# A change to a kernel

A Trainium2 kernel in raw Bass. Each change is traced through the code before it is run; then its result is given, and at the end why.

## The inputs

From the reference program:

~~~python
kernel_name = 'mk_recurrent_d2_jaxref_r8_273d60'
~~~

The reference program's inputs, by name, type and shape:

~~~text
L0_attn_x: float32 [2, 1024, 128]
L0_attn_w_qkv: float32 [128, 3072]
L0_attn_b_qkv: float32 [3072]
L0_attn_w_out: float32 [1024, 128]
L0_attn_b_out: float32 [128]
L0_ffn_router_w: float32 [128, 16]
L0_ffn_router_bias: float32 [16]
L0_ffn_expert_gate_w: float32 [15, 128, 64]
L0_ffn_expert_up_w: float32 [15, 128, 64]
L0_ffn_expert_down_w: float32 [15, 64, 128]
L0_ffn_conv_w: float32 [64, 128, 3]
L0_ffn_shared_up_w: float32 [128, 64]
L0_ffn_shared_down_w: float32 [64, 128]
L1_attn_gamma: float32 [128]
L1_attn_w_qkv: float32 [128, 3072]
L1_attn_w_out: float32 [1024, 128]
L1_ffn_w1_w: float32 [512, 128]
L1_ffn_w1_s: float32 [512]
L1_ffn_w2_w: float32 [512, 128]
L1_ffn_w2_s: float32 [512]
L1_ffn_h1_w: float32 [512, 512]
L1_ffn_h1_s: float32 [512]
L1_ffn_h2_w: float32 [512, 512]
L1_ffn_h2_s: float32 [512]
L1_ffn_w3_w: float32 [128, 512]
L1_ffn_w3_s: float32 [128]
~~~

## The kernel

This version passes the check below. Parts that the changes do not touch are left out, as marked.

~~~python
import math
from contextlib import ExitStack
import concourse.bass as bass
from concourse import mybir
F32 = mybir.dt.float32
F32R = mybir.dt.float32r
ACT = mybir.ActivationFunctionType
ALU = mybir.AluOpType
AX_X = mybir.AxisListType.X
P = 128
SEQS, LEN = 2, 1024
TOKENS = SEQS * LEN
CH = 512
CHUNKS = TOKENS // CH
# ... lines 15 to 19 left out
TT = CH // P
EXPERTS = 16
EPAIRS = EXPERTS // 2
HALO = 2
# ... lines 24 to 34 left out
KB = 1024
W_QK = 2 * P
W_V = W_QK + P
class Place:
    def __init__(self, nc, ctx, tag=""):
        self.nc, self.ctx, self.tag = nc, ctx, tag
    def sb(self, name, shape, dt=F32):
        return self.ctx.enter_context(self.nc.sbuf_tensor(self.tag + name, shape, dt))
    def ps(self, name, shape):
        return self.ctx.enter_context(self.nc.psum_tensor(self.tag + name, shape, F32))
    def sem(self, name):
        return self.ctx.enter_context(self.nc.semaphore(self.tag + name))
# ... lines 47 to 51 left out
        self.nc, self.at, self.tag = nc, -(-start // 32) * 32, tag
    def sb(self, name, shape, dt=F32):
        t = self.nc.alloc_sbuf_tensor_at(self.tag + name, shape, dt, offset=self.at)
        self.at += -(-4 * math.prod(shape[1:]) // 32) * 32
        return t
class Const:
    pass
def tile(t):
    return slice(t * P, t * P + P)
# ... lines 61 to 74 left out
def first_norm(nc, c, a, x, xn, eps, weights_t, moe_raw, moe_w, sel_raw, sel, w, room, at, banks,
# ... lines 76 to 80 left out
    rb = room.sb("rb", [P, TT, EXPERTS])
# ... lines 82 to 95 left out
    centred, squares = (room.sb(n, [P, SEQS, CH]) for n in ("cen", "sq"))
    norm, inverse = (room.sb(n, [P, 2, TT]) for n in ("norm", "inv"))
    less = room.sb("less", [P, P])
    s_x = [at.sem(f"s_x{i}") for i in range(CHUNKS)]
    s_ident, s_cols, s_wq, s_wo, s_mask, s_bq, s_bk, s_bv, s_pos, s_l, s_raw = (
        at.sem(n) for n in ("s_ident", "s_cols", "s_wq", "s_wo0", "s_mask0", "s_bq", "s_bk", "s_bv", "s_pos", "s_l", "s_raw"))
    s_wkv = [at.sem(f"s_wkv{i}") for i in range(2)]
    s_fill, s_mean, s_cen, s_sq, s_var, s_sd, s_rs, s_spread, s_cur, s_less = (
        at.sem(n + "0") for n in ("s_fill", "s_mean", "s_cen", "s_sq", "s_var", "s_sd", "s_rs", "s_spread", "s_cur", "s_less"))
    s_logits, s_lg, s_whi, s_parts, s_route, s_rex, s_turn, s_wt, s_pad = (
        at.sem(n) for n in ("s_logits", "s_lg", "s_whi0", "s_parts", "s_route", "s_rex", "s_turn", "s_wt", "s_pad"))
# ... lines 107 to 120 left out
    TILES = (slice(0, 1), slice(1, TT))
    bank = [banks[:, n, :] for n in (6, 7)]
# ... lines 123 to 127 left out
    def sync(sp):
# ... lines 129 to 149 left out
        sp.dma_start(rb[:, :, :], a["rb"].rearrange("p (t n) -> p t n", t=TT)).then_inc(s_l, 16)
# ... lines 151 to 159 left out
    def tensor_var(pe, p, to):
        pe.wait_ge(s_sq, p + 1)
        for t in range(TT):
            mm = pe.matmul(to[:, t:t + 1], squares[:, p % 2, tile(t)], c.mean[:, 0:1], start=True, stop=True)
        mm.then_inc(s_var, 1)
    def tensor_spread(pe, p, to):
        for t in range(TT):
            mm = pe.transpose(to[:, tile(t)], inverse[:, p % 2, t:t + 1].to_broadcast([P, P]), c.ident[:, :])
        mm.then_inc(s_spread, 1)
    def tensor_first_mean(pe, p):
        pe.wait_ge(s_x[p], 16)
        for seq in range(SEQS):
            mm = pe.matmul(piece(two_banks[p], p)[:, seq, :], c.mean[:, :], piece(firsts(x), p)[:, seq, :],
                           start=True, stop=True)
        mm.then_inc(s_mean, 1)
    def tensor_first_var(pe, p):
        pe.wait_ge(s_sq, p + 1)
        for seq in range(SEQS):
            for t in range(TT)[TILES[p]]:
                mm = pe.matmul(two_banks[p][:, seq, t:t + 1], squares[:, seq, tile(t)], c.mean[:, 0:1],
                               start=True, stop=True)
        mm.then_inc(s_var, 1)
    def tensor_first_spread(pe, p):
        pe.wait_ge(s_rs, p + 1)
        for seq in range(SEQS):
            for t in range(TT)[TILES[p]]:
                mm = pe.transpose(two_banks[p][:, seq, tile(t)], inverse[:, seq, t:t + 1].to_broadcast([P, P]),
                                  c.ident[:, :])
        mm.then_inc(s_spread, 1)
    def tensor_awake(pe, times):
        for _ in range(times):
            pe.matmul(banks[:, 0, 0:P], c.mean[:, :], c.mean[:, :], start=True, stop=True)
# ... lines 192 to 200 left out
    def tensor_logits(pe, of):
        for t in of:
            first = HALO + t % TT * P
            mm = pe.matmul(bank[0][:, t * EXPERTS:(t + 1) * EXPERTS], xn[:, t // TT, first:first + P], rw[:, :],
# ... lines 205 to 209 left out
    def tensor(pe, i):
# ... lines 211 to 221 left out
        elif i == VAR:
            for p in (2, 3):
                tensor_var(pe, p, bank[0][:, p % 2 * TT:p % 2 * TT + TT])
        elif i in SPREAD:
            pe.wait_ge(s_rs, 3)
# ... lines 227 to 231 left out
        else:
            pe.wait_ge(s_route, ROUTE["lo"])
            k = TURNED[i]
            for t in range(TT):
                mm = pe.transpose(bank[0][:, tile(t)], cm[:, k * TT + t, :], c.ident[:, :])
            mm.then_inc(s_turn, 1)
    def bank_free(pe, i):
# ... lines 239 to 241 left out
        elif i == VAR:
            pe.wait_ge(s_sd, 3)
        elif i in SPREAD:
# ... lines 245 to 247 left out
        elif i in TURNED:
            pe.wait_ge(s_wt, TURNED[i] + 1)
    def scalar_square(act, p):
        act.wait_ge(s_mean, p + 1)
        act.wait_ge(s_cur, 2)
        act.activation(squares[:, p % 2, :], bank[p % 2], ACT.Square).then_inc(s_sq, 1)
        act.activation(centred[:, p % 2, :], bank[p % 2], ACT.Copy).then_inc(s_cen, 1)
    def scalar_table(act):
        act.activation(c.idle[:, :], eps[:, :], ACT.Exp)
    def scalar_begin(act):
        load_queries(act, a, w, s_bq)
        act.wait_ge(s_fill, 1)
        act.activation(norm[:, 0, 0:1], eps[:, :], ACT.Sqrt)
        scalar_first_square(act, 0)
        scalar_first_root(act, 0)
    def scalar_first_square(act, p):
        act.wait_ge(s_cen, p + 1)
        act.activation(piece(squares, p), piece(centred, p), ACT.Square).then_inc(s_sq, 1)
    def scalar_first_root(act, p):
        act.wait_ge(s_var, p + 1)
        act.activation(norm[:, :, TILES[p]], two_banks[p][:, :, TILES[p]], ACT.Sqrt, bias=eps[:, :]).then_inc(s_sd, 1)
    def scalar(act, i):
# ... lines 270 to 272 left out
        elif i == VAR:
            act.wait_ge(s_var, CHUNKS)
            act.activation(norm[:, :, :].rearrange("r p t -> r (p t)"), bank[0][:, 0:2 * TT], ACT.Sqrt, bias=eps[:, :])\
               .then_inc(s_sd, 1)
# ... lines 277 to 279 left out
        elif i in TURNED:
# ... lines 281 to 283 left out
    def vector_norm(dve, p):
        dve.wait_ge(s_spread, p + 1)
        dve.wait_ge(s_cen, p + 1)
        dve.tensor_tensor(xn[:, ORDER[p], HALO:], centred[:, p % 2, :], bank[0], ALU.mult).then_inc(s_cur, 1)
    def vector_first_centre(dve, p):
        dve.wait_ge(s_mean, p + 1)
        dve.tensor_tensor(piece(centred, p), piece(firsts(x), p), piece(two_banks[p], p), ALU.subtract).then_inc(s_cen, 1)
# ... lines 291 to 294 left out
    def vector_inverse(dve, p):
        dve.wait_ge(s_sd, p + 1)
        dve.reciprocal(inverse[:, :, TILES[p]], norm[:, :, TILES[p]]).then_inc(s_rs, 1)
    def vector_first_norm(dve, p):
        dve.wait_ge(s_spread, p + 1)
        dve.tensor_tensor(piece(firsts(xn)[:, :, HALO:], p), piece(centred, p), piece(two_banks[p], p), ALU.mult)\
           .then_inc(s_cur, 1)
    def vector_end(dve, i):
        if i == VAR:
            dve.wait_ge(s_sd, 3)
            dve.reciprocal(inverse[:, :, :], norm[:, :, :]).then_inc(s_rs, 1)
        elif i in SPREAD:
            vector_norm(dve, SPREAD[i])
        elif i == LOGITS:
            dve.wait_ge(s_logits, 1)
            dve.tensor_tensor(lg[:, :, :], bank[0][:, 0:ALL * EXPERTS].rearrange("r (k t n) -> r k (t n)", k=CHUNKS, n=EXPERTS),
                              rb[:, :, :].rearrange("p t n -> p (t n)").unsqueeze(1).to_broadcast([P, CHUNKS, TT * EXPERTS]),
# ... lines 312 to 316 left out
    def vector(dve, i):
# ... lines 318 to 322 left out
        elif i == LOGITS + 2:
# ... lines 324 to 329 left out
            dve.tensor_tensor(pr[:, :, E], ex[:, :, :], wide(rsm), ALU.mult).then_inc(s_route, 1)
# ... lines 331 to 337 left out
        elif i == LOGITS + 6:
            dve.wait_ge(s_route, ROUTE["two_eps"])
            dve.reciprocal(rtwo[:, :], two_eps[:, :]).then_inc(s_route, 1)
            dve.scalar_tensor_tensor(out=wt[:, :, :], in0=rep[:, :, E], scalar=0.0, in1=pr[:, :, E], op0=ALU.is_lt,
                                     op1=ALU.mult).then_inc(s_route, 1)
            dve.wait_ge(s_route, ROUTE["wt"])
            dve.tensor_tensor(cw[:, :, :], wt[:, :, :], wide(rtwo), ALU.mult).then_inc(s_route, 1)
# ... lines 345 to 367 left out
    def gpsimd_begin(pool):
        pool.memset(c.mean[:, :], 1.0 / P)
        pool.memset(eps[:, :], LN_EPS).then_inc(s_fill, 1)
        pool.memset(c.ones[:, :], 1.0)
        pool.memset(xn[:, 0, 0:HALO], 0.0)
        pool.memset(xn[:, HALVES, 0:HALO], 0.0)
# ... lines 374 to 379 left out
        pool.tensor_tensor(less[:, :], c.ident[:, :], c.mean[:, :], ALU.subtract).then_inc(s_less, 1)
    def gpsimd(pool, i):
        if i == 0:
            pool.wait_ge(s_cur, 2)
            pool.tensor_copy(xn[:, 1:CHUNKS:HALVES, 0:HALO], xn[:, 0:CHUNKS:HALVES, CH:CH + HALO])
# ... lines 385 to 409 left out
def head_attention(nc, c, xn, w, f, room, at, banks, s_oc):
# ... lines 411 to 418 left out
    QU = HEADS // UNIT
    UNITS = 3 * QU
# ... lines 421 to 435 left out
    s_bvh = at.sem("s_bvh")
# ... lines 437 to 442 left out
    s_same = at.sem("s_same")
    s_pj, s_q, s_k, s_vo, s_kb = (at.sem(n) for n in ("s_pj", "s_q", "s_k", "s_vo", "s_kb"))
    s_wvhi, s_wvlo, s_xvhi, s_xvlo, s_vst = (at.sem(n) for n in ("s_wvhi", "s_wvlo", "s_xvhi", "s_xvlo", "s_vst"))
    s_vt = [at.sem(f"s_vt{i}") for i in range(2)]
    s_score, s_mul, s_red, s_wide, s_o = (at.sem(n) for n in ("s_score", "s_mul", "s_red", "s_wide", "s_o"))
    s_top, s_sub, s_ex, s_sum, s_rec, s_prob, s_pt, s_ptc, s_y, s_yc = (
        at.sem(n) for n in ("s_top", "s_sub", "s_ex", "s_sum", "s_rec", "s_prob", "s_pt", "s_ptc", "s_y", "s_yc"))
# ... lines 450 to 453 left out
    def tokens_of(b):
        at_token = HALO + b % TT * BLK
        return xn[:, b // TT:CHUNKS:HALVES, at_token:at_token + BLK]
# ... lines 457 to 462 left out
    def wait_tokens(engine, b):
        engine.wait_ge(f.s_cur, 1 if b == 0 else 2 if b < TT else CHUNKS)
    def wait_heads(engine):
        for sem in f.s_wkv:
            engine.wait_ge(sem, 16)
# ... lines 468 to 471 left out
    FIRST, EACH = 2 * QU, UNITS // 2
    def units(i, of):
        all_units = [divmod(FIRST + i * EACH + u, UNITS) for u in of]
        return [(b, u) for b, u in all_units if b < BLOCKS]
    def tensor_project(pe, b, u):
        n = b * UNITS + u
        if u == 0 and b in (0, 1, TT):
# ... lines 479 to 569 left out
    def tensor_begin(pe):
        for u in range(FIRST):
# ... lines 572 to 620 left out
    def vector_same(dve, i, half):
# ... lines 622 to 624 left out
        dve.tensor_tensor(sm[half][:, :, :, :], scores, own_token.to_broadcast([P, SEQS, GROUPS // 2, HD]), ALU.mult)\
# ... lines 626 to 639 left out
    def vector_begin(dve):
        for u in range(FIRST):
# ... lines 642 to 676 left out
    def vector_last(dve):
# ... lines 678 to 687 left out
        dve.tensor_tensor(over_rows(prob[n % 2]), ex[n % 2][:, :, :, :], over_heads(rtotal[n % 2]), ALU.mult)\
# ... lines 689 to 730 left out
    def scalar_exp(act, n):
        act.wait_ge(s_sub, n + 1)
        act.activation(ex[n % 2][:, :, :, :], ex[n % 2][:, :, :, :], ACT.Exp, scale=SCALE).then_inc(s_ex, 1)
# ... lines 734 to 771 left out
    def gpsimd_wide(pool, n, r):
# ... lines 773 to 775 left out
        for seq in range(SEQS):
            t = pt[:, seq, r, :, :].rearrange("r h t -> r t h")
            d = pool.tensor_tensor(wide[r][:, seq, :, :, :],
                                   t.unsqueeze(3).to_broadcast([P, G // 2, HEADS, GROUPS]),
                                   own[:, :].unsqueeze(1).unsqueeze(1).to_broadcast([P, G // 2, HEADS, GROUPS]), ALU.mult)
# ... lines 781 to 803 left out
        pool.wait_ge(f.s_bk, 16 * 2 * SEQS)
        for j in range(QU):
            gpsimd_keys(pool, 0, j)
        gpsimd_tokens(pool, 0)
        pool.wait_ge(s_wvhi, 1)
        pool.tensor_tensor(w.wkv_lo[:, :, HD:P], w.wkv[:, :, HD:P], w.wv_hi[:, :, :].bitcast(F32), ALU.subtract).then_inc(s_wvlo, 1)
        pool.wait_ge(s_same, 1)
    def gpsimd(pool, i):
        n = i - 1
        if i >= 2:
            gpsimd_wide(pool, i - 2, 0)
        if 0 <= n:
            pool.wait_ge(s_top, n + 1)
            pool.tensor_tensor(ex[n % 2][:, :, :, :], sc[n % 2][:, :, :, :], over_heads(top[n % 2]), ALU.subtract)\
                .then_inc(s_sub, 1)
        if i >= 2:
            gpsimd_wide(pool, i - 2, 1)
        if 0 <= n:
            if n >= 2:
                pool.wait_ge(s_pt, n - 1)
            pool.wait_ge(s_rec, n + 1)
            pool.tensor_tensor(over_rows(prob[n % 2]), ex[n % 2][:, :, :, :], over_heads(rtotal[n % 2]), ALU.mult)\
                .then_inc(s_prob, 1)
        if i % 2 and i // 2 + 1 < BLOCKS:
            gpsimd_tokens(pool, i // 2 + 1)
        if i % 2 == 0 and i // 2 + 1 < BLOCKS:
            for j in range(QU):
                gpsimd_keys(pool, i // 2 + 1, j)
        f.gpsimd(pool, i)
    s.sync, s.scalar_begin = sync, scalar_begin
    s.tensor_begin, s.tensor, s.tensor_scores = tensor_begin, tensor, tensor_scores
    s.vector_begin, s.vector, s.vector_last = vector_begin, vector, vector_last
    s.scalar = scalar
    s.gpsimd_begin, s.gpsimd = gpsimd_begin, gpsimd
    s.tensor_outs, s.tensor_turn, s.tensor_y, s.gpsimd_wide = tensor_outs, tensor_turn, tensor_y, gpsimd_wide
    s.scalar_exp, s.scalar_out, s.scalar_turned, s.scalar_y = scalar_exp, scalar_out, scalar_turned, scalar_y
    s.s_mul, s.s_ptc, s.s_oc, s.s_yc = s_mul, s_ptc, s_oc, s_yc
    return s
def experts(nc, c, f, head, x, xn, xr, xr_hi, xr_lo, eps, weights_t, moe_w, sel, at, only, keep):
    s = Const()
    banks = at.banks(*((n, [P, CH]) for n in ("g_ps0", "u_ps0", "g_ps1", "u_ps1", "w_ps0", "w_ps1", "y_ps", "n_ps")))
    g_ps, u_ps, w_ps = ([banks[i][:, :] for i in of] for of in ((0, 2), (1, 3), (4, 5)))
    y_ps, n_ps = (t[:, :] for t in banks[6:])
    x_hi, x_lo = ([only.sb(f"xm_{part}{i}", [P, HALO + CH], F32R) for i in range(2)] for part in ("hi", "lo"))
    sg, su = ([only.sb(f"{n}{i}", [P, CH]) for i in range(2)] for n in ("sg", "su"))
    RING = 4
    h = [only.sb(f"h{i}", [P, CH]) for i in range(RING)]
# ... lines 851 to 873 stand in the diff
            return 0, ()
        return n // EPAIRS - 1, NORMS[slice(*NORMS_AT[n % EPAIRS])] if n % EPAIRS else ()
    def parts(n):
        return n // EPAIRS - 2 if n % EPAIRS == 0 and n >= 2 * EPAIRS else None
    def gates(kn):
        return (n_ps, n_ps) if kn < LAST else (gate[:, :], new[:, :])
    def means(kn):
        return n_ps if kn < CHUNKS - 1 else y_ps
    def scalar_root_table(act):
        act.activation(idle[:, :], eps[:, :], ACT.Sqrt)
    def hi_lo(w, e):
        return [t[:, tile(e)] for t in moe_w[w]]
    now = slice(HALO, HALO + CH)
    def tensor_norm(pe, kn, name):
        if name == "mean":
            pe.wait_ge(s_new, kn + 1)
            pe.matmul(means(kn), c.mean[:, :], x[:, kn, :], start=True, stop=True).then_inc(s_mean, 1)
        elif name == "var":
            pe.wait_ge(s_sq, kn + 1)
            for t in range(TT):
                mm = pe.matmul(n_ps[:, t:t + 1], squares[:, tile(t)], c.mean[:, 0:1], start=True, stop=True)
            mm.then_inc(s_var, 1)
        elif name == "spread":
            pe.wait_ge(s_rs, kn + 1)
            for t in range(TT):
# ... lines 899 to 911 stand in the diff
            mm.then_inc(s_rspread, 1)
    def scalar_norm(act, kn, name):
        if name == "gate":
            if kn == 0:
                act.wait_ge(head.s_yc, head.TURNS)
            elif kn < LAST:
                act.wait_ge(s_xr, kn)
            if kn == LAST:
                act.wait_ge(s_y, ALL)
            else:
                act.wait_ge(s_sum, kn + 1)
            act.activation(gates(kn)[0], y_ps if kn == LAST else res[:, :], ACT.Silu).then_inc(s_gate, 1)
        elif name == "sq":
            act.wait_ge(s_cen, kn + 1)
            act.activation(squares[:, :], centred[:, :], ACT.Square).then_inc(s_sq, 1)
# ... lines 927 to 938 stand in the diff
    def vector_norm(dve, kn, name):
        if name == "sum":
            dve.wait_ge(s_y, (kn + 1) * EPAIRS)
            dve.wait_ge(s_own, kn + 1)
            dve.tensor_tensor(res[:, :], own[:, :], y_ps, ALU.add).then_inc(s_sum, 1)
        elif name == "gated":
            dve.wait_ge(s_gate, kn + 1)
            dve.scalar_tensor_tensor(out=gates(kn)[1], in0=c.y[:, kn * CH:kn * CH + CH], scalar=c.cols[:, 0:1],
                                     in1=gates(kn)[0], op0=ALU.add, op1=ALU.mult).then_inc(s_gated, 1)
        elif name == "new":
            dve.wait_ge(s_gated, kn + 1)
            dve.tensor_tensor(x[:, kn, :], x[:, kn, :], gates(kn)[1], ALU.add).then_inc(s_new, 1)
        elif name == "cen":
            dve.wait_ge(s_mean, kn + 1)
# ... lines 953 to 964 stand in the diff
            dve.reciprocal(rinverse[:, :], rclip[:, :]).then_inc(s_rrs, 1)
        elif name == "xr":
            dve.wait_ge(s_gcol, 1)
            dve.wait_ge(s_rspread, kn + 1)
            dve.scalar_tensor_tensor(out=xr[:, kn, :], in0=xn[:, kn, now], scalar=gcol[:, :], in1=n_ps,
                                     op0=ALU.mult, op1=ALU.mult).then_inc(s_xr, 1)
        elif name == "xr_lo":
            dve.wait_ge(s_xrhi, kn + 1)
            dve.tensor_tensor(xr_lo[:, kn, :], xr[:, kn, :], xr_hi[:, kn, :].bitcast(F32), ALU.subtract)\
               .then_inc(s_xrlo, 1)
    def tensor_gates(pe, n):
        def product(to, w, e, k, cut, first, last):
            hi, lo = hi_lo(w, e)
            pe.matmul(to, hi, x_hi[k % 2][:, cut], start=first, stop=False)
            pe.matmul(to, lo, x_hi[k % 2][:, cut], start=False, stop=False)
            return pe.matmul(to, hi, x_lo[k % 2][:, cut], start=False, stop=last)
        k, e = n // EPAIRS, n % EPAIRS
        if e == 0:
            pe.wait_ge(s_xlo, k + 1)
        if n == 0:
            pe.wait_ge(f.s_parts, f.PARTS)
        if n == 1:
            pe.wait_ge(head.s_mul, 2 * head.TURNS)
        if n >= 2:
            pe.wait_ge(s_sg, n - 1)
        mm = product(g_ps[n % 2], "wg", e, k, now, True, e < EPAIRS - 1)
        if e == EPAIRS - 1:
            product(g_ps[n % 2], "wc", 0, k, slice(0, CH), False, False)
            mm = product(g_ps[n % 2], "wc", 1, k, slice(1, 1 + CH), False, True)
        mm.then_inc(s_g, 1)
        if n >= 2:
            pe.wait_ge(s_su, n - 1)
        product(u_ps[n % 2], "wu", e, k, now, True, True).then_inc(s_u, 1)
    def tensor_weights(pe, n):
        k, e = n // EPAIRS, n % EPAIRS
        if e == 0 and k:
            pe.wait_ge(s_own, k)
        if n == 1:
            pe.wait_ge(head.s_ptc, head.TURNS)
        if n >= 2:
            pe.wait_ge(s_h, n - 1)
        pe.matmul(w_ps[n % 2], sel[:, tile(e)], weights_t[:, k, :], start=True, stop=True).then_inc(s_w, 1)
    def tensor(pe, n):
        k, e = n // EPAIRS, n % EPAIRS
        after_y = e == 0 and k
        if n < ALL:
            tensor_gates(pe, n)
# ... lines 1012 to 1015 left out
            tensor_weights(pe, n)
        kn, names = norms(n)
        for name in names:
            tensor_norm(pe, kn, name)
        if n < ALL and e == EPAIRS - 1:
            pe.wait_ge(s_h, n)
            pe.matmul(w_ps[0], sel[:, EPAIRS * P:], weights_t[:, k, :], start=True, stop=True).then_inc(s_w8, 1)
    def tensor_down(pe, n):
        t = n - 2
        if 0 <= t < ALL:
            k_y, e_y = t // EPAIRS, t % EPAIRS
            if t == 0:
                pe.wait_ge(head.s_oc, 2 * head.TURNS - 1)
            if e_y == 0 and k_y:
                pe.wait_ge(s_sum, k_y)
            if t == ALL - 1:
                pe.wait_ge(s_own, CHUNKS)
                pe.matmul(y_ps, c.ident[:, :], own[:, :], start=False, stop=False)
            pe.wait_ge(s_hlo, t + 1)
            hi, lo = hi_lo("wd", e_y)
            r = t % RING
            pe.matmul(y_ps, hi, h_hi[r][:, :], start=e_y == 0, stop=False)
            pe.matmul(y_ps, lo, h_hi[r][:, :], start=False, stop=False)
            pe.matmul(y_ps, hi, h_lo[r][:, :], start=False, stop=e_y == EPAIRS - 1).then_inc(s_y, 1)
    def scalar_x(act):
        act.activation(x_hi[0][:, :], xn[:, 0, :], ACT.Copy).then_inc(s_xhi, 1)
    def scalar(act, n):
        k, e = n // EPAIRS, n % EPAIRS
        if n < ALL:
            if n >= 2:
                act.wait_ge(s_su, n - 1)
            act.wait_ge(s_g, n + 1)
            act.activation(sg[n % 2][:, :], g_ps[n % 2], ACT.Silu).then_inc(s_sg, 1)
        kn, names = norms(n)
        for name in names:
            if name in FIRST:
                scalar_norm(act, kn, name)
        t = n - 1
        if 0 <= t < ALL:
            r = t % RING
            if t >= RING:
                act.wait_ge(s_y, t - RING + 1)
            act.wait_ge(s_h, t + 1)
            act.activation(h_hi[r][:, :], h[r][:, :], ACT.Copy).then_inc(s_hhi, 1)
        if e == 3 and k + 1 < CHUNKS:
            if k >= 1:
                act.wait_ge(s_u, k * EPAIRS)
            act.activation(x_hi[(k + 1) % 2][:, :], xn[:, k + 1, :], ACT.Copy).then_inc(s_xhi, 1)
# ... lines 1064 to 1070 stand in the diff
    def vector_x(dve):
        dve.wait_ge(s_xhi, 1)
        dve.tensor_tensor(x_lo[0][:, :], xn[:, 0, :], x_hi[0][:, :].bitcast(F32), ALU.subtract).then_inc(s_xlo, 1)
    def vector(dve, n):
        k, e = n // EPAIRS, n % EPAIRS
        if n == 0:
            dve.wait_ge(f.s_cols, 16)
            dve.tensor_scalar(gcol[:, :], c.cols[:, 1:2], 1.0, float(P) ** 0.5, ALU.add, ALU.mult).then_inc(s_gcol, 1)
        dve.wait_ge(s_u, n + 1)
        dve.wait_ge(s_sg, n + 1)
        dve.tensor_tensor(su[n % 2][:, :], sg[n % 2][:, :], u_ps[n % 2], ALU.mult).then_inc(s_su, 1)
        if n >= RING:
            dve.wait_ge(s_hlo, n - RING + 1)
        dve.wait_ge(s_w, n + 1)
        dve.wait_ge(s_su, n + 1)
        dve.tensor_tensor(h[n % RING][:, :], su[n % 2][:, :], w_ps[n % 2], ALU.mult).then_inc(s_h, 1)
        if e == EPAIRS - 1:
            if k:
                dve.wait_ge(s_sum, k)
            dve.wait_ge(s_w8, k + 1)
            dve.tensor_tensor(own[:, :], xn[:, k, now], w_ps[0], ALU.mult).then_inc(s_own, 1)
        kn, names = norms(n)
        for name in names:
            vector_norm(dve, kn, name)
        if parts(n) is not None:
            vector_norm(dve, parts(n), "xr_lo")
    def gpsimd_xr_lo(pool, kn):
        pool.wait_ge(s_xrlo, kn)
        pool.wait_ge(s_xrhi, kn + 1)
        pool.tensor_tensor(xr_lo[:, kn, :], xr[:, kn, :], xr_hi[:, kn, :].bitcast(F32), ALU.subtract).then_inc(s_xrlo, 1)
    def gpsimd(pool, n):
        k, e = n // EPAIRS, n % EPAIRS
        t = n - 1
        if 0 <= t < ALL:
            r = t % RING
            if t >= RING:
                pool.wait_ge(s_y, t - RING + 1)
            pool.wait_ge(s_hhi, t + 1)
            pool.tensor_tensor(h_lo[r][:, :], h[r][:, :], h_hi[r][:, :].bitcast(F32), ALU.subtract).then_inc(s_hlo, 1)
        if e == 3 and k + 1 < CHUNKS:
            pool.wait_ge(s_xhi, k + 2)
            pool.tensor_tensor(x_lo[(k + 1) % 2][:, :], xn[:, k + 1, :], x_hi[(k + 1) % 2][:, :].bitcast(F32),
                               ALU.subtract).then_inc(s_xlo, 1)
    s.ALL, s.res = ALL, res
    s.tensor, s.scalar, s.vector, s.gpsimd = tensor, scalar, vector, gpsimd
    s.tensor_gates, s.tensor_weights, s.tensor_down = tensor_gates, tensor_weights, tensor_down
    s.scalar_x, s.vector_x = scalar_x, vector_x
    s.tensor_norm, s.scalar_norm, s.vector_norm = tensor_norm, scalar_norm, vector_norm
# ... lines 1119 to 1121 left out
    s.s_gate, s.s_cen, s.s_sd, s.s_xn, s.s_rsd, s.s_xr, s.s_xrlo = s_gate, s_cen, s_sd, s_xn, s_rsd, s_xr, s_xrlo
    return s
def second_attention(nc, c, head, e, a, xr, xr_hi, xr_lo, early, pairs, late, at):
    s = Const()
    BLOCK = P // TT
    w_raw = early.sb("w_raw", [P, PAIRS, W_V])
    wo = early.sb("wo", [P, PAIRS, P])
    q_max = early.sb("q_max", [P, LEN], F32R)
    minus = early.sb("minus", [P, P], F32R)
    mx_part = early.sb("mx_part", [P, 2, KT, 2])
    mx_row, mx_turned = early.sb("mx_row", [P, BLOCK], F32R), early.sb("mx_turned", [P, BLOCK])
    w_hi, w_lo = (pairs.sb(n, [P, PAIRS, W_QK], F32R) for n in ("w_hi", "w_lo"))
    q_raw = e.res[:, :]
    TWO = 2 * P
    q_hi, q_lo, k_hi, d_hi = ([place.sb(n, [P, size], F32R) for place in (pairs, late)]
                              for n, size in (("q_hi", LEN), ("q_lo", LEN), ("k_hi", LEN), ("d_hi", LEN - TWO)))
    d_all, d_lo = [], []
    for place in (pairs, late):
        d_all.append(Region(nc, place.at).sb("d_all", [P, LEN]))
        d_lo.append(place.sb("d_lo", [P, LEN], F32R))
    k_all = early.sb("k_all", [P, LEN - TWO])
    v_cur = late.sb("v_cur", [P, 2, KT, P])
    RING = 6
    prob = late.sb("prob", [P, RING, 2, CH])
    acc = late.sb("acc", [P, HALVES, 2, CH])
    o_sum, rden, o_n = (late.sb(n, [P, HALVES, CH]) for n in ("o_sum", "rden", "o_n"))
    st_ps, mx_ps, o_ps, pj_ps = at.banks(("st_ps", [P, 2, 2, CH]), ("mx_ps", [P, 2, CH]), ("o_ps", [P, CH]),
                                         ("pj_ps", [P, CH]))
    s_fill, s_rowfill, s_w, s_wo, s_whi, s_wlo = (
        at.sem(n) for n in ("s_fill", "s_rowfill", "s_w1", "s_wo", "s_whi1", "s_wlo"))
    s_pj, s_first = at.sem("s_pj"), at.sem("s_first")
    s_st, s_exp, s_acc, s_pv = (at.sem(n) for n in ("s_st", "s_exp", "s_acc", "s_pv"))
    s_mx, s_mxr, s_row, s_turned, s_max = (at.sem(n) for n in ("s_mx", "s_mxr", "s_row", "s_turned1", "s_max"))
    s_v, s_den, s_osum, s_rcp, s_on, s_out = (
        at.sem(n) for n in ("s_v", "s_den", "s_osum", "s_rcp", "s_on", "s_out"))
    s_qhi, s_lo, s_khi, s_kall, s_d = (at.sem(n) for n in ("s_qhi", "s_lo", "s_khi", "s_kall", "s_d"))
    s_qraw = at.sem("s_qraw")
    s_dhi, s_dlo = (at.sem(n) for n in ("s_dhi", "s_dlo"))
    BATCHES = 8
    ADDS = 14
    RCPS = 4
    INVERT = {6: (0, 0, 0), 7: (0, 1, 0), 0: (0, 2, -1), 1: (0, 3, -1),
              2: (1, 0, -1), 3: (1, 1, -1), 4: (1, 2, -1), 5: (1, 3, -1)}
    QK = (("qk", 1, 0), ("qk", 0, 0), ("qk", 0, 1), ("qk", 1, 1))
    SLOT_CUT = 12
    BEFORE = (QK[0], QK[1], QK[2], QK[3], None, ("v", 0), None, ("v", 1))
    AFTER = {1: ("den", 1), 3: ("out", 0), 5: ("den", 0), 7: ("out", 1)}
    AHEAD = {**{u: 1 for u in QK}, ("v", 0): 1, ("v", 1): 1, ("den", 0): 0,
# ... lines 1170 to 1177 stand in the diff
    def before(m, b):
        if BEFORE[b] is None:
            return None
        q = m + AHEAD[BEFORE[b]]
        return (q, BEFORE[b]) if 0 <= q < STEPS else None
    def after(m, b):
        if b not in AFTER:
            return None
        q = m + AHEAD[AFTER[b]]
        return (q, AFTER[b]) if 0 <= q < STEPS else None
    def maximum(m, b, second):
        n = 2 * (BATCHES * m + b + 5) + second - 1
        return (n // 16, n % 16) if 0 <= n < 16 * STEPS else None
    def maxima_there(m, b):
        if not three(m, b):
            return None
        q, n = maximum(m, b, 1)
        return q, ("max", n)
# ... lines 1196 to 1202 stand in the diff
        return divmod((16 * q + n + 1) // 2 - 5, BATCHES)
    def second_there(q, n):
        return n % 2 == 0 and three(*batch_of(q, n))
    def apart(q, n):
        return three(*batch_of(q, n))
    first_out, all_out, count = {}, {}, 0
    for q in range(STEPS):
        for n in range(16):
            first_out[q, n] = count + 1
            count += 2 if apart(q, n) else 1
            all_out[q, n] = count
    MXR_END = count
    def aside(q, u):
        if u not in BEFORE:
            return False
        b = BEFORE.index(u)
        return three(q - AHEAD[u], b)
    turns = [(0, QK[3]), (0, ("v", 0)), (0, ("v", 1)), (0, QK[2])]
    turns += [u for m in range(STEPS + 1) for b in range(BATCHES)
              for u in [before(m, b), after(m, b)] + norm_at(m, b) if u]
    pj_uses = turns[:4]
    pj_uses += [u for m in range(STEPS + 1) for b in range(BATCHES)
                for u in [maxima_there(m, b), unit_there(m, b), after(m, b)] + norm_at(m, b) if u and u[1] != ("norm", "mean")]
    turn_of = {turn: n for n, turn in enumerate(pj_uses)}
    count_of = {turn: n + 1 for n, turn in enumerate([t for t in turns if t[1][0] != "norm"])}
    def half_of(half):
        return slice(half * CH, half * CH + CH)
    def rows(h):
        return slice(HD * h, HD * h + HD)
    def chunk(q, half):
        return q // PAIRS * HALVES + half
    def sync(sp):
        sp.wait_ge(head.s_yc, head.TURNS)
        for p in range(PAIRS):
            sp.dma_start(w_raw[:, p, :], a["w1"][p, :, :]).then_inc(s_w, 16)
        for p in range(PAIRS):
            sp.dma_start(wo[:, p, :], a["wo1"][p, :, :]).then_inc(s_wo, 16)
    def sync_max(sp, q, half):
        sp.wait_ge(s_turned, 2 * q + half + 1)
        if q:
            sp.wait_ge(s_st, 16 * (q - 1) + KT * half + 2)
        else:
            sp.wait_ge(s_fill, 1)
        heads = q_max[0:P:HD, half_of(half)].bitcast(F32).rearrange("h (i n) -> h i n", i=TT)
        for block in range(TT):
            of = slice(block * BLOCK, block * BLOCK + BLOCK)
            sp.dma_start(heads[:, :, of], mx_turned[of.start:of.start + 2 * TT, :]).then_inc(s_max, 16)
    def bank_free(pe, turn):
        if turn == 0:
            pe.wait_ge(e.s_xr, LAST)
            return
        unit_out(pe, *pj_uses[turn - 1])
    def unit_out(pe, q, u):
        if u[0] == "max":
            pe.wait_ge(s_mxr, all_out[q, u[1]])
        elif u[0] == "qk":
            _, t, half = u
            if t and q == 0:
                pe.wait_ge(s_kall, half + 1)
            else:
                pe.wait_ge(s_d if t else s_lo, 2 * q + half + 1)
        elif u[0] == "v":
            pe.wait_ge(s_v, 2 * q + u[1] + 1)
        elif u[0] == "den":
            pe.wait_ge(s_den, 2 * q + u[1] + 1)
# ... lines 1268 to 1278 stand in the diff
        p = q % PAIRS
        to = unit_bank(q, u)
        if (q, u) == (0, QK[0]):
            pe.wait_ge(e.s_sg, e.ALL - 1)
        elif (q, u) == (0, QK[1]):
            pe.wait_ge(e.s_su, e.ALL - 1)
        elif aside(q, u):
            pe.wait_ge(s_mxr, all_out[maximum(q - AHEAD[u], BEFORE.index(u), 0)])
        else:
            bank_free(pe, turn_of[q, u])
        if u[0] == "qk":
            _, t, half = u
            if u == QK[0] and q < PAIRS:
                pe.wait_ge(s_wlo, q + 1)
            if u == QK[0] and q % PAIRS == 0:
                pe.wait_ge(e.s_xrlo, chunk(q, 1) + 1)
            hi, lo = xr_hi[:, chunk(q, half), :], xr_lo[:, chunk(q, half), :]
            pe.matmul(to, w_hi[:, p, tile(t)], hi, start=True, stop=False)
            pe.matmul(to, w_hi[:, p, tile(t)], lo, start=False, stop=False)
            mm = pe.matmul(to, w_lo[:, p, tile(t)], hi, start=False, stop=True)
        elif u[0] == "v":
            for i in range(TT):
                for h in range(2):
                    mm = pe.matmul(to[rows(h), tile(i)], xr[:, chunk(q, u[1]), i * P + h * HD:i * P + h * HD + HD],
                                   w_raw[:, p, W_QK:W_V], start=True, stop=True, skip_group_check=True)
        elif u[0] == "den":
            half = u[1]
            pe.wait_ge(s_acc, ADDS * q + 7 * (half + 1))
            for h in range(2):
                mm = pe.matmul(pj_ps[rows(h), :], c.ones[:, 0:HD], acc[:, half, h, :],
                               start=True, stop=True, skip_group_check=True)
        else:
            half = u[1]
            if q == 0 and half == 0:
                pe.wait_ge(s_wo, 16 * PAIRS)
            pe.wait_ge(s_on, 2 * q + half + 1)
            for h in range(2):
                mm = pe.matmul(pj_ps[rows(h), :], wo[:, p, rows(h)], o_n[:, half, :], start=True, stop=True,
                               skip_group_check=True)
        mm.then_inc(s_first if q == 0 and u in QK[:2] else s_pj, 1)
    def maxima_banks(q, n):
        if q == 0 and early_bank(n) is not None:
            return [st_ps[:, early_bank(n), h, :] for h in range(2)]
        if second_there(q, n):
            return [mx_ps[:, 0, :], pj_ps[:, :]]
        return [mx_ps[:, h, :] for h in range(2)]
    def early_bank(n):
# ... lines 1326 to 1355 left out
    def tensor_scores(pe, m, slot):
# ... lines 1357 to 1377 left out
        if fresh:
            if j == 0:
                pe.wait_ge(s_max, 16 * TT * (2 * m + half + 1))
# ... lines 1381 to 1398 left out
    def tensor_awake(pe, times):
        pe.wait_ge(e.s_gate, CHUNKS)
        for _ in range(times):
            pe.matmul(o_ps[:, :], w_hi[:, 0, tile(0)], xr_hi[:, 0, :], start=True, stop=True)
# ... lines 1403 to 1423 left out
    def tensor(pe, m, b):
# ... lines 1425 to 1445 left out
        for q, u in norm_at(m, b):
            if u[1] != "mean":
                bank_free(pe, turn_of[q, u])
            e.tensor_norm(pe, LAST, u[1])
# ... lines 1450 to 1456 left out
    def scalar_unit(act, q, u):
# ... lines 1458 to 1475 left out
        elif u[0] == "v":
# ... lines 1477 to 1479 left out
            act.activation(v_cur[:, q % 2, TT * u[1]:TT * u[1] + TT, :],
                           unit_bank(q, u).rearrange("p (t n) -> p t n", t=TT), ACT.Copy).then_inc(s_v, 1)
# ... lines 1482 to 1495 left out
    def scalar_begin(act):
# ... lines 1497 to 1504 left out
        e.scalar_norm(act, LAST, "gate")
        scalar_unit(act, 0, ("v", 1))
        scalar_unit(act, 0, QK[2])
    def scalar(act, m, b):
        if m < STEPS:
            for slot in (2 * b, 2 * b + 1):
# ... lines 1511 to 1516 left out
                act.activation(prob[:, n % RING, :, :], st_ps[:, slot % 2, :, :], ACT.Exp, scale=SCALE).then_inc(s_exp, 1)
        names = NORMS_AT.get((m, b), ())
        for name in names:
            if name not in ROOTS:
                e.scalar_norm(act, LAST, name)
# ... lines 1522 to 1525 left out
        roots = [name for name in names if name in ROOTS]
# ... lines 1527 to 1534 left out
        for name in roots:
            e.scalar_norm(act, LAST, name)
# ... lines 1537 to 1567 left out
    def vector_maxima(dve, q, n):
# ... lines 1569 to 1576 left out
        if n in (7, 15):
            first = 0 if n == 7 else TT
            dve.wait_ge(s_mxr, all_out[q, n])
            dve.reduce_max(mx_row[:, 0:2 * TT].rearrange("p (h i) -> p h i", h=2), mx_part[:, :, first:first + TT, :], AX_X)\
# ... lines 1581 to 1583 left out
            if turned:
                dve.wait_ge(s_max, 16 * TT * turned)
# ... lines 1586 to 1595 left out
    def vector_normalize(dve, q, half):
# ... lines 1597 to 1600 left out
        dve.tensor_tensor(o_n[:, half, :], o_sum[:, half, :], rden[:, half, :], ALU.mult).then_inc(s_on, 1)
    def vector_begin(dve):
# ... lines 1603 to 1612 left out
        e.vector_norm(dve, LAST, "gated")
        e.vector_norm(dve, LAST, "new")
        vector_maxima(dve, 0, 10)
    def vector(dve, m, b):
# ... lines 1617 to 1622 left out
        for name in NORMS_AT.get((m, b), ()):
            e.vector_norm(dve, LAST, name)
# ... lines 1625 to 1652 left out
    def gpsimd(pool, m, slot):
# ... lines 1654 to 1656 left out
        if (m, slot) == XR_LO_AT:
            e.gpsimd_xr_lo(pool, LAST)
        if j == 0:
            return
        new, total = prob[:, (16 * m + slot) % RING, :, :], acc[:, half, :, :]
# ... lines 1662 to 1669 left out
        pool.tensor_tensor(total, old, new, ALU.add).then_inc(s_acc, 1)
# ... lines 1671 to 1681 left out
def last_network(nc, c, e, t2, a, x, xn, out, raw, at, token_places, weight_place, pair_place, raw_place, late_place):
# ... lines 1683 to 1689 left out
    RING = 3
# ... lines 1691 to 1695 left out
    gate, res, fin = (late_place.sb(n, [P, CH]) for n in ("gate_m", "res_m", "fin"))
    idle = c.idle
    BANKS = 7
    bank = at.banks(*((f"bank{i}", [P, CH]) for i in range(BANKS + 1)))
    s_raw, s_hi_w, s_lo_w, s_lo_v = at.sem("s_raw2"), at.sem("s_hi_w"), at.sem("s_lo_w"), at.sem("s_lo_v")
    s_full = [at.sem(f"s_full{i}") for i in range(BANKS)]
    s_sg, s_t, s_a, s_hi, s_hi_a, s_lo = (at.sem(n) for n in ("s_sgm", "s_t", "s_a", "s_him", "s_hi_a", "s_lom"))
    s_xhi, s_xlo, s_last, s_gate, s_mul, s_fin, s_store = (
        at.sem(n) for n in ("s_xhim", "s_xlom", "s_last", "s_gatem", "s_mul", "s_fin", "s_store"))
# ... lines 1705 to 1709 left out
    def use(k, layer, m, second=0):
# ... lines 1711 to 1721 left out
    def sync_raw(sp):
        sp.wait_ge(e.s_xrlo, CHUNKS)
# ... lines 1724 to 1777 left out
    part_no = {(k, i): sum(len(p) for p in PARTS[:k]) + i + 1 for k in range(CHUNKS) for i in range(len(PARTS[k]))}
# ... lines 1779 to 1821 left out
    def scalar_first(act, k, m):
# ... lines 1823 to 1826 left out
        act.activation(sg[m % 2][:, :], bank[b][:, :], ACT.Silu, scale=col(0, m)).then_inc(s_sg, 1)
# ... lines 1828 to 1831 left out
    def scalar_hidden(act, k, layer, m):
# ... lines 1833 to 1836 left out
        act.activation(whole[w_no % RING][:, :], bank[b][:, :], ACT.Gelu, scale=col(1 + layer, m)).then_inc(s_a, 1)
    def scalar_last(act, k):
        for i, of in enumerate(PARTS[k]):
# ... lines 1840 to 1842 left out
            act.activation(gate[:, of], last_bank(i)[:, of], ACT.Silu, scale=col(4, 0)).then_inc(s_gate, 1)
    def vector_x(dve, k):
# ... lines 1845 to 1850 left out
        dve.tensor_copy(x_hi[:, :], xn[:, k, HALO:]).then_inc(s_xhi, 1)
        dve.wait_ge(s_xhi, k + 1)
        dve.tensor_tensor(x_lo[:, :], xn[:, k, HALO:], x_hi[:, :].bitcast(F32), ALU.subtract).then_inc(s_xlo, 1)
# ... lines 1854 to 1857 left out
    def vector_first(dve, k, m):
# ... lines 1859 to 1866 left out
        dve.scalar_tensor_tensor(out=whole[w_no % RING][:, :], in0=bank[b][:, :], scalar=col(1, m), in1=sg[m % 2][:, :],
                                 op0=ALU.mult, op1=ALU.mult).then_inc(s_t, 1)
# ... lines 1869 to 1889 left out
    def vector_last(dve, k):
        for i, of in enumerate(PARTS[k]):
            tokens = slice(k * CH + of.start, k * CH + of.stop)
            dve.wait_ge(s_gate, part_no[k, i])
            dve.tensor_tensor(res[:, of], c.y[:, tokens], gate[:, of], ALU.mult).then_inc(s_mul, 1)
# ... lines 1895 to 1906 left out
def two_layers(nc, a, out):
    with ExitStack() as ctx:
        at = Place(nc, ctx)
        c = Const()
        c.ident = at.sb("ident", [P, P])
        c.ones = at.sb("ones", [P, P])
        c.mean = at.sb("mean", [P, P])
# ... lines 1914 to 1916 left out
        xn = at.sb("xn", [P, CHUNKS, HALO + CH])
# ... lines 1918 to 1920 left out
        xr = at.sb("xr", [P, CHUNKS, CH])
        xr_hi, xr_lo = (at.sb(n, [P, CHUNKS, CH], F32R) for n in ("xr_hi", "xr_lo"))
# ... lines 1923 to 1930 left out
        FIRST = nc.sbuf_base
        room = Region(nc, FIRST)
# ... lines 1933 to 1941 left out
        HEAD = room.at
        room = Region(nc, HEAD, "ha_")
        banks, = at.banks(("ha_banks", [P, 8, CH]))
        s_oc = at.sem("ha_s_oc")
        first = first_norm(nc, c, a, x, xn, eps, weights_t, moe_raw, moe_w, sel_raw, sel, w, room, at,
                           banks, s_oc)
        head = head_attention(nc, c, xn, w, first, room, Place(nc, ctx, "ha_"), banks, s_oc)
        w.wo, w.bq, w.bk, w.pos, w.mask_h, w.mask_g = (room.sb("head_" + n, [P, *size]) for n, size in HEAD_W.items())
        only = Region(nc, HEAD)
        keep = Region(nc, HEAD + 41 * KB)
        pairs = Region(nc, HEAD + 56 * KB)
        early = Region(nc, HEAD + 91 * KB)
        late = Region(nc, FIRST)
        e = experts(nc, c, first, head, x, xn, xr, xr_hi, xr_lo, eps, weights_t, moe_w, sel, at, only, keep)
        t2 = second_attention(nc, c, head, e, a, xr, xr_hi, xr_lo, early, pairs, late, at)
# ... lines 1957 to 1960 left out
        end = last_network(nc, c, e, t2, a, x, xn, out, raw, at, token_places, Region(nc, WEIGHTS), Region(nc, HEAD + 56 * KB),
                           Region(nc, HEAD + 91 * KB), Region(nc, FIRST))
# ... lines 1963 to 2156 left out
def kernel(**inputs):
# ... lines 2158 to 2180 left out
    a["rb"] = np.tile(i["L0_ffn_router_bias"], (P, TT))
    conv = i["L0_ffn_conv_w"]
    for n, name, shared in (("wg", "gate", conv[:, :, HALO].T), ("wu", "up", i["L0_ffn_shared_up_w"])):
# ... lines 2184 to 2225 left out
~~~

## The check

Each version is built for the chip and then run in the instruction-level simulator with its race detector on. The run must end, and the outputs must be finite and agree with the reference within bounds. A version can fail by a data race, a semaphore race, a deadlock, NaN or inf, wrong values, a read of memory that it has not written, or a refusal by the build. The simulator fills memory that was never written with NaN and refuses most reads of bytes that still belong to an earlier tile. The race detector takes semaphore waits and drains, with what follows from them, as order. Queue order serves between TensorE's matmuls and transposes, except in the row-tile case below; on another engine it does not order a compute instruction's write after an earlier compute instruction's read, whatever the distance. It also counts as data races, when nothing orders them, two engines on one PSUM bank and 32-partition quadrant, reads included; two matmuls from different row tiles of one tiling mode into one bank and quadrant; and two Pool instructions in which different Q7 cores both read or both write the same 16 partitions, the cores being counted from each operand's start partition. A wait on an engine's compute instruction covers its earlier compute instructions. Most reads of SBUF or PSUM bytes last written under another tensor's name are refused, padding included.

## Change 1, to the kernel above

~~~diff
--- before.py
+++ after.py
@@ -851,23 +851,24 @@
     h_hi, h_lo = ([only.sb(f"h{i}{part}", [P, CH], F32R) for i in range(RING)] for part in ("hi", "lo"))
     gcol, idle = keep.sb("gcol", [P, 1]), c.idle
     own, gate, res, new = (keep.sb(n, [P, CH]) for n in ("own", "gate", "res", "new"))
-    centred, squares, rsquares = (keep.sb(n, [P, CH]) for n in ("n1cen", "n1sq", "r1sq"))
-    norm, inverse, rnorm, rclip, rinverse = (keep.sb(n, [P, TT]) for n in ("n1norm", "n1inv", "r1norm", "r1clip", "r1inv"))
+    centred, squares = (keep.sb(n, [P, CH]) for n in ("n1cen", "n1sq"))
+    norm, inverse, root, rnorm, rclip, rinverse = (
+        keep.sb(n, [P, TT]) for n in ("n1norm", "n1inv", "n1root", "r1norm", "r1clip", "r1inv"))
     s_g, s_u, s_w, s_sg, s_su, s_h, s_hhi, s_hlo, s_y = (
         at.sem(n) for n in ("s_g", "s_u", "s_w", "s_sg", "s_su", "s_h", "s_hhi", "s_hlo", "s_y"))
     s_xhi, s_xlo, s_w8, s_own, s_sum, s_gate, s_gated, s_new = (
         at.sem(n) for n in ("s_xhi", "s_xlo", "s_w8", "s_own", "s_sum", "s_gate", "s_gated", "s_new"))
     s_mean, s_cen, s_sq, s_var, s_sd, s_rs, s_spread, s_xn = (
         at.sem(n) for n in ("s_mean", "s_cen", "s_sq", "s_var", "s_sd", "s_rs", "s_spread", "s_xn"))
-    s_rsq, s_rvar, s_rsd, s_rclip, s_rrs, s_rspread, s_xr, s_xrhi, s_xrlo = (
-        at.sem(n) for n in ("s_rsq", "s_rvar", "s_rsd", "s_rclip", "s_rrs", "s_rspread", "s_xr", "s_xrhi", "s_xrlo"))
+    s_rsd, s_rnorm, s_rclip, s_rrs, s_rspread, s_xr, s_xrhi, s_xrlo = (
+        at.sem(n) for n in ("s_rsd", "s_rnorm", "s_rclip", "s_rrs", "s_rspread", "s_xr", "s_xrhi", "s_xrlo"))
     s_gcol = at.sem("s_gcol")
     ALL = CHUNKS * EPAIRS
     LAST = CHUNKS - 1
-    NORMS = ("sum", "gate", "gated", "new", "mean", "cen", "sq", "var", "sd", "rs", "spread", "xn",
-             "rsq", "rvar", "rsd", "rclip", "rrs", "rspread", "xr", "xr_hi", "xr_lo")
-    NORMS_AT = ((), (0, 1), (1, 4), (4, 6), (6, 10), (10, 12), (12, 17), (17, 19))
-    FIRST = ("sq", "rsq")
+    NORMS = ("sum", "gate", "gated", "new", "mean", "cen", "sq", "var", "sd", "rsd", "rs", "rnorm", "rclip", "rrs",
+             "spread", "xn", "rspread", "xr", "xr_hi", "xr_lo")
+    NORMS_AT = ((), (0, 1), (1, 4), (4, 6), (6, 14), (14, 16), (16, 18), (18, 18))
+    FIRST = ("sq",)
     ROOTS = ("sd", "rsd")
     def norms(n):
         if n < EPAIRS or n >= ALL:
@@ -899,13 +900,9 @@
                 mm = pe.matmul(n_ps[:, tile(t)], inverse[:, t:t + 1].to_broadcast([P, P]), c.ident[:, :],
                                start=True, stop=True)
             mm.then_inc(s_spread, 1)
-        elif name == "rvar":
-            pe.wait_ge(s_rsq, kn + 1)
-            for t in range(TT):
-                mm = pe.matmul(n_ps[:, t:t + 1], rsquares[:, tile(t)], c.ones[:, 0:1], start=True, stop=True)
-            mm.then_inc(s_rvar, 1)
         elif name == "rspread":
             pe.wait_ge(s_rrs, kn + 1)
+            pe.wait_ge(s_xn, kn + 1)
             for t in range(TT):
                 mm = pe.matmul(n_ps[:, tile(t)], rinverse[:, t:t + 1].to_broadcast([P, P]), c.ident[:, :],
                                start=True, stop=True)
@@ -927,12 +924,8 @@
         elif name == "sd":
             act.wait_ge(s_var, kn + 1)
             act.activation(norm[:, :], n_ps[:, 0:TT], ACT.Sqrt, bias=eps[:, :]).then_inc(s_sd, 1)
-        elif name == "rsq":
-            act.wait_ge(s_xn, kn + 1)
-            act.activation(rsquares[:, :], xn[:, kn, now], ACT.Square).then_inc(s_rsq, 1)
         elif name == "rsd":
-            act.wait_ge(s_rvar, kn + 1)
-            act.activation(rnorm[:, :], n_ps[:, 0:TT], ACT.Sqrt).then_inc(s_rsd, 1)
+            act.activation(root[:, :], n_ps[:, 0:TT], ACT.Sqrt, scale=float(P)).then_inc(s_rsd, 1)
         elif name == "xr_hi":
             act.wait_ge(s_xr, kn + 1)
             act.activation(xr_hi[:, kn, :], xr[:, kn, :], ACT.Copy).then_inc(s_xrhi, 1)
@@ -953,12 +946,16 @@
             dve.tensor_tensor(centred[:, :], x[:, kn, :], means(kn), ALU.subtract).then_inc(s_cen, 1)
         elif name == "rs":
             dve.wait_ge(s_sd, kn + 1)
+            dve.wait_ge(s_rsd, kn + 1)
             dve.reciprocal(inverse[:, :], norm[:, :]).then_inc(s_rs, 1)
         elif name == "xn":
             dve.wait_ge(s_spread, kn + 1)
             dve.tensor_tensor(xn[:, kn, now], centred[:, :], n_ps, ALU.mult).then_inc(s_xn, 1)
+        elif name == "rnorm":
+            dve.wait_ge(s_rs, kn + 1)
+            dve.tensor_tensor(rnorm[:, :], root[:, :], inverse[:, :], ALU.mult).then_inc(s_rnorm, 1)
         elif name == "rclip":
-            dve.wait_ge(s_rsd, kn + 1)
+            dve.wait_ge(s_rnorm, kn + 1)
             dve.tensor_scalar(rclip[:, :], rnorm[:, :], RMS_EPS, None, ALU.max).then_inc(s_rclip, 1)
         elif name == "rrs":
             dve.wait_ge(s_rclip, kn + 1)
@@ -1064,7 +1061,7 @@
         if parts(n) is not None:
             scalar_norm(act, parts(n), "xr_hi")
         for name in names:
-            if name in ROOTS:
+            if name == "sd":
                 scalar_root_table(act)
             if name not in FIRST:
                 scalar_norm(act, kn, name)
@@ -1170,8 +1167,8 @@
              ("den", 1): -1, ("out", 0): -1, ("out", 1): -1}
     MX = [(i, keys) for first in (0, TT) for keys in range(2) for i in range(first, first + TT)]
     LAST = CHUNKS - 1
-    NORMS_AT = {(0, 0): ("mean",), (0, 1): ("cen", "sq"), (0, 2): ("var", "sd"), (0, 3): ("rs", "spread"),
-                (0, 4): ("xn", "rsq", "rvar", "rsd"), (0, 6): ("rclip", "rrs"), (0, 7): ("rspread",),
+    NORMS_AT = {(0, 0): ("mean",), (0, 1): ("cen", "sq"), (0, 2): ("var", "sd", "rsd"),
+                (0, 3): ("rs", "rnorm", "rclip", "rrs", "spread"), (0, 4): ("xn",), (0, 7): ("rspread",),
                 (1, 0): ("xr",), (1, 1): ("xr_hi",)}
     XR_LO_AT = 2, KT
     ROOTS = ("sd", "rsd")
@@ -1196,7 +1193,7 @@
     def unit_there(m, b):
         return None if three(m, b) else before(m, b)
     def norm_at(m, b):
-        return [(LAST, ("norm", n)) for n in NORMS_AT.get((m, b), ()) if n in ("mean", "var", "spread", "rvar", "rspread")]
+        return [(LAST, ("norm", n)) for n in NORMS_AT.get((m, b), ()) if n in ("mean", "var", "spread", "rspread")]
     def three(m, b):
         return m >= 1 and b % (BATCHES // 2) != 0 and BATCHES * m + b < BATCHES * (STEPS - 1) + 3
     def batch_of(q, n):
@@ -1268,11 +1265,9 @@
         elif u[0] == "out":
             pe.wait_ge(s_out, 2 * q + u[1] + 1)
         elif u[1] == "var":
-            pe.wait_ge(e.s_sd, CHUNKS)
+            pe.wait_ge(e.s_rsd, CHUNKS)
         elif u[1] == "spread":
             pe.wait_ge(e.s_xn, CHUNKS)
-        elif u[1] == "rvar":
-            pe.wait_ge(e.s_rsd, CHUNKS)
         else:
             pe.wait_ge(e.s_xr, CHUNKS)
     def tensor_unit(pe, q, u):
~~~

### Trace

1. The diff, hunk by hunk.
 - Tiles in `keep`: `rsquares` [P, CH] goes, `root` [P, TT] comes. Semaphores `s_rsq` and `s_rvar` go, `s_rnorm` comes.
 - `NORMS` drops to 20 names, with new `NORMS_AT` cuts and `FIRST = ("sq",)`.
 - PE: `rvar` goes, and `rspread` also waits `s_xn`.
 - ACT: `rsq` goes. `rsd` reads `n_ps[:, 0:TT]`, scale P, into `root`, with no wait of its own.
 - DVE: `rs` also waits `s_rsd`. A new `rnorm` = root * inverse. `rclip` waits `s_rnorm`.
 - Dummy table activation only before `sd`.
 - Second attention: new `NORMS_AT`, `rvar` leaves `norm_at`, and `unit_out` for `var` waits `e.s_rsd`.

2. Are the values the same? The old rnorm was sqrt(sum xn²) over 128 rows. With xn = centred * inverse and inverse = 1/sqrt(var+eps), that sum is P*var/(var+eps). The new form is `ACT.Sqrt, scale=float(P)` on var, giving sqrt(P*var), times inverse. `squares` against `c.mean` (1/P) leaves var in `n_ps` without eps, and the eps enters `sd` only as bias. Var is a mean of squares, so the root takes no negative input. A zero var gives rnorm 0, which `ALU.max` with `RMS_EPS` lifts before the reciprocal. Algebraically equal, with differences of rounding size.

3. The indices. sum 0, gate 1, gated 2, new 3, mean 4, cen 5, sq 6, var 7, sd 8, rsd 9, rs 10, rnorm 11, rclip 12, rrs 13, spread 14, xn 15, rspread 16, xr 17, xr_hi 18, xr_lo 19. Cuts for e=1..7: sum; gate,gated,new; mean,cen; sq..rrs; spread,xn; rspread,xr; none. `xr_hi` comes through `parts(n)` at n=16, 24, 32 for kn 0, 1, 2, and `xr_lo` at n=16, 24 for kn 0, 1. All names of the cuts run once for each of kn 0, 1, 2.

4. Does ACT's `rsd` see a finished var? At n=12 (kn=0), `sd` does `act.wait_ge(s_var, 1)` and `rsd` stands behind it on the same queue. At n=20 and n=28 the waits are 2 and 3. The wait precedes both reads. `sd` writes `norm` and `rsd` writes `root`, so nothing passes between the two. The operands (PSUM source, SBUF destination, immediate scale) are legal for ScalarE.

5. Can PE overwrite the bank while `rsd` still reads it? `spread` does `pe.wait_ge(s_rs, kn + 1)`. DVE issues that reciprocal only after `wait_ge(s_sd, kn + 1)` and `wait_ge(s_rsd, kn + 1)`. So `s_rs` implies that `rsd` is done. The added wait is what makes this hold.

6. DVE's chain at e=4. `rnorm` reads `inverse`, written by the instruction just before it. The Trainium skill warns in its VectorE page that the DRAIN does not make a same-engine read after write safe. Here `dve.wait_ge(s_rs, kn + 1)` stands between. `root` is covered by the `s_rsd` wait in `rs`. `rclip` waits `s_rnorm`, `rrs` waits `s_rclip`, and PE's `rspread` waits `s_rrs`.

7. Reuse of the small tiles, kn=1 over kn=0. `root`: ACT at n=20 has waited `s_cen` 2 for `sq`, a DVE instruction after rnorm of kn=0. `inverse`: PE's spread read precedes its var of kn=1, seen through `s_sd`, and DVE's own rnorm read was waited by `s_rnorm`. `rnorm`: its reader rclip was waited by `s_rclip`. `rclip` and `rinverse`: DVE waited `s_rspread` 1 in `xr`, and PE had waited `s_rrs` 1 and read `rinverse` by then. kn=2 repeats with one more.

8. What did the removed `rsq` carry? It took `s_xn` to ACT, then PE, then DVE. Two things need that. First, PE's rspread overwrites `n_ps`, which DVE's `xn` reads; this is now held by `pe.wait_ge(s_xn, kn + 1)`. Second, `xr` reads `xn[:, kn, now]` just written by DVE; it waits `s_rspread`, which follows `s_xn`. `centred` is rewritten by `cen` of the next chunk after the same chain. Both duties are taken over.

9. `n_ps` after xr. The next writer is ACT's gate of kn+1 with `act.wait_ge(s_xr, kn)` using its own index, for example 1 at kn=1. PE's mean then waits `s_new`. With `xr` moved from e=7 to e=6 this only comes earlier.

10. Can the moved steps deadlock in the experts? At e=4, ACT does sq early, PE var, ACT sd and rsd, DVE rs..rrs. No PE name of that slot waits on DVE's rs. At e=5, PE spread needs `s_rs` from DVE's slot 4. At e=6, rspread needs `s_xn` from DVE's slot 5, which needs only PE's spread of slot 5 beyond its ordinary work. `xr` then waits PE's rspread of the same slot. No circle appears.

11. Chunk 3 in the second attention. (0,2): PE var, ACT sd, rsd. (0,3): DVE rs, rnorm, rclip, rrs, and PE spread. (0,4): DVE xn. (0,7): PE rspread waits `s_rrs` 4 and `s_xn` 4, both issued by (0,4). `xr` and `xr_hi` stay. Are all waits met? The bank's next user after var waits `e.s_rsd` 4, which ACT issues right behind sd. After spread the next user waits `e.s_xn` 4, issued at (0,4). `turn_of` is built from `norm_at`, so dropping `rvar` removes it from both the list and PE's loop. `count_of` filters norms out and is unchanged. The lines around the roots in `scalar` (1527 to 1534) are left out.

12. Space and new addresses. `keep` begins at HEAD+41 KB with 15360 bytes before `pairs`. Now it holds 32 + 4*2048 + 2*2048 + 6*32 = 12512, down from 14528. The small tiles move to offset 12320, where `rsquares` lay. Are head attention's readers there finished? ACT waited `head.s_yc` TURNS in gate of kn=0, and DVE waited `s_gate` 1, both before any of these writes. Each tile's TT columns are fully written before the first read. Late reuse by `sync_raw` waits `e.s_xrlo` CHUNKS, behind every use.

13. Leftover names. The printed lines hold no `rsquares`, `s_rsq`, `s_rvar` or `"rvar"`. The export line names `s_rsd` and `s_xn`, both still made. Lines 1119 to 1121 are left out. The table change is harmless by printed code: `idle` is only a dummy output, and rsd follows sd with the same function.

14. Weighing. No fault was found. The riskiest new access is ACT's waitless `rsd` read of `n_ps` beside PE's later spread write; `dve.wait_ge(s_rsd, kn + 1)` before the reciprocal closes it. Second comes rspread over a bank still read by `xn`, closed by `pe.wait_ge(s_xn, kn + 1)`. What remains is the unseen lines around the roots. The forecast is a pass.

Verdict before the run: it passes the check (chance of passing: 88 in 100).

### Result

The version passed the check. It also gave the right result on a Trainium2 chip.

## Why change 1 passed

A near version failed with a data race:

~~~text
PsumBankConflict: PSUM bank conflict (core 0): PE WRITE(n_ps) and the earlier Activation READ(n_ps) both use PSUM bank 7, partitions 0-31, and nothing orders them: the earlier instruction is Activation instruction #283 and engine PE is only synchronized with Activation instructions through #282.
Prior Instruction I-9115 : ACT Activation out=[dt.float32@n1root_156_set:[[4, 128], [1, 4]]] in=[dt.float32@n_ps_set:[[512, 128], [1, 4]], 0, 128, 0] func=ActivationFunctionType.Sqrt  update:S[s_rsd]++1
[cut]
~~~

From that version to this one:

~~~diff
--- before.py
+++ after.py
@@ -868,5 +868,5 @@
     NORMS = ("sum", "gate", "gated", "new", "mean", "cen", "sq", "var", "sd", "rsd", "rs", "rnorm", "rclip", "rrs",
              "spread", "xn", "rspread", "xr", "xr_hi", "xr_lo")
-    NORMS_AT = ((), (0, 1), (1, 4), (4, 6), (6, 13), (13, 15), (15, 16), (16, 17))
+    NORMS_AT = ((), (0, 1), (1, 4), (4, 6), (6, 14), (14, 16), (16, 18), (18, 18))
     FIRST = ("sq",)
     ROOTS = ("sd", "rsd")
@@ -947,4 +947,5 @@
         elif name == "rs":
             dve.wait_ge(s_sd, kn + 1)
+            dve.wait_ge(s_rsd, kn + 1)
             dve.reciprocal(inverse[:, :], norm[:, :]).then_inc(s_rs, 1)
         elif name == "xn":
@@ -952,5 +953,4 @@
             dve.tensor_tensor(xn[:, kn, now], centred[:, :], n_ps, ALU.mult).then_inc(s_xn, 1)
         elif name == "rnorm":
-            dve.wait_ge(s_rsd, kn + 1)
             dve.wait_ge(s_rs, kn + 1)
             dve.tensor_tensor(rnorm[:, :], root[:, :], inverse[:, :], ALU.mult).then_inc(s_rnorm, 1)
~~~

The riskiest place is bank 7, `n_ps`. ACT's `rsd` now reads the same four columns of var as `sd`, into `root`, one instruction later, and PE's `spread` then overwrites the bank after only `pe.wait_ge(s_rs, kn + 1)`. The order holds because DVE's `rs` does `dve.wait_ge(s_rsd, kn + 1)` before the reciprocal that raises `s_rs`.

The near version had that wait in `rnorm`, after the reciprocal. There `s_rs` implied `sd` only. Its message names the unprotected read: Activation #283, a Sqrt with scale 128 from `n_ps` into `n1root`, raising `s_rsd`, with PE synchronized only through #282. Number 282 is likely `sd`, and the PE write is likely `spread` in the experts' loop, since the message does not name it. The cuts in `NORMS_AT` change which slot issues each step, and the near version's end at index 17, so they leave out `xr`. They do not supply this order.

The rule is in the check and the message: two engines on one PSUM bank and quadrant need an order. The PSUM page of the Trainium skill reports the collision as real on trn2.

The other duty of the removed steps, keeping `rspread` off the bank while `xn` reads it, passes to `pe.wait_ge(s_xn, kn + 1)`.

The trace in hindsight. The forecast was right. Step 5 decided it: the `s_rsd` wait stands before the reciprocal, so `s_rs` covers `rsd`. The near version's conflict confirms that this wait matters.

Step 9 is false in one case: "The next writer is ACT's gate of kn+1". For kn=2 the gate of chunk 3 uses `(gate[:, :], new[:, :])`, not `n_ps`. The bank next goes to the second attention's PE unit at turn 0, which does `pe.wait_ge(e.s_xr, LAST)`, that is 3, so the order still holds.

Step 11 rested partly on left-out lines around the roots, and step 13 left lines 1119 to 1121 unseen. The pass settles that they neither deadlock nor spoil values in the simulator, and the chip gave the right result too.

To carry over. When a second ScalarE read of a PSUM bank is added behind an existing one, check that what the next TensorE write waits for covers the new read, not just the first: for example a wait on the new read's own increment or on that of a later ScalarE compute instruction, made by TensorE itself or, before it raises the releasing semaphore, by another engine.
